# A change to a kernel

A Trainium2 kernel in raw Bass for eight cores. Each change is traced through the code before it is run; then its result is given, and at the end why.

## The inputs

From the reference program:

~~~python
kernel_name = 'mk_sandwich_d1_jaxref_1024_fbf93a'
def setup_inputs(seed: int = 0):
    np.random.seed(seed)
    _w = jnp.asarray
    def _L0_attn_setup():
        import jax, jax.numpy as jnp
        import numpy as np
        SHIFTS = (-32, -16, -4, -1, 1, 4, 16, 32)
        LN_EPS = 1e-05
        key = jax.random.key(seed)
        k_x, k_g, k_v, k_gm, k_bt = jax.random.split(key, 5)
        B, L, D = (4, 4096, 1024)
        n = len(SHIFTS) + 1
        scale = 1.0 / np.sqrt(D)
        x = jax.random.normal(k_x, (B, L, D), dtype=jnp.float32)
        gate_W = jax.random.normal(k_g, (n * D, D), dtype=jnp.float32) * scale
        value_W = jax.random.normal(k_v, (D, D), dtype=jnp.float32) * scale
        gamma = jnp.ones((D,), dtype=jnp.float32)
        beta = jnp.zeros((D,), dtype=jnp.float32)
        return {'x': x, 'gate_W': gate_W, 'value_W': value_W, 'gamma': gamma, 'beta': beta}
    _L0_attn_in = _L0_attn_setup()
    def _L0_ffn_setup():
        import jax, jax.numpy as jnp
        import numpy as np
        B, S, D_MODEL, D_HIDDEN = (4, 2048, 1024, 4096)
        def act_quant(x):
            scale = 127.0 / jnp.clip(jnp.max(jnp.abs(x), axis=-1, keepdims=True), 1e-05)
            return jnp.clip(jnp.round(x * scale), -128, 127) / scale
        def weight_quant(w):
            scale = 1.0 / jnp.clip(jnp.mean(jnp.abs(w)), 1e-05)
            return jnp.clip(jnp.round(w * scale), -1, 1) / scale
        def bit_linear(x, w):
            xq = x + jax.lax.stop_gradient(act_quant(x) - x)
            wq = w + jax.lax.stop_gradient(weight_quant(w) - w)
            return jnp.einsum('bsd,hd->bsh', xq, wq)
        def depthwise_conv1d(x_bcl, w, b):
            y = jax.lax.conv_general_dilated(x_bcl, w, window_strides=(1,), padding=[(1, 1)], dimension_numbers=('NCH', 'OIH', 'NCH'), feature_group_count=x_bcl.shape[1])
            return y + b[None, :, None]
        key = jax.random.key(seed)
        ks = jax.random.split(key, 5)
        lim1 = 1.0 / np.sqrt(D_MODEL)
        lim2 = 1.0 / np.sqrt(D_HIDDEN)
        limc = 1.0 / np.sqrt(3.0)
        return {'x': jax.random.normal(ks[0], (B, S, D_MODEL), dtype=jnp.float32), 'w1': jax.random.uniform(ks[1], (D_HIDDEN, D_MODEL), jnp.float32, -lim1, lim1), 'conv_w': jax.random.uniform(ks[2], (D_HIDDEN, 1, 3), jnp.float32, -limc, limc), 'conv_b': jax.random.uniform(ks[3], (D_HIDDEN,), jnp.float32, -limc, limc), 'w2': jax.random.uniform(ks[4], (D_MODEL, D_HIDDEN), jnp.float32, -lim2, lim2)}
    _L0_ffn_in = _L0_ffn_setup()
    _d = {
        "L0_attn_x": _L0_attn_in["x"],
        "L0_attn_gate_W": _L0_attn_in["gate_W"],
        "L0_attn_value_W": _L0_attn_in["value_W"],
        "L0_attn_gamma": _L0_attn_in["gamma"],
        "L0_attn_beta": _L0_attn_in["beta"],
        "L0_ffn_w1": _L0_ffn_in["w1"],
        "L0_ffn_conv_w": _L0_ffn_in["conv_w"],
        "L0_ffn_conv_b": _L0_ffn_in["conv_b"],
        "L0_ffn_w2": _L0_ffn_in["w2"],
    }
    _x0 = _d["L0_attn_x"]
    _d["L0_attn_x"] = jax.random.normal(jax.random.fold_in(jax.random.key(seed), 1), (4, 8192, 1024), dtype=_x0.dtype)
    del _x0
    return _d
~~~

## The kernel

This version passes the check below. Parts that the changes do not touch are left out, as marked.

~~~python
import contextlib
import numpy as np
import ml_dtypes
import concourse.bass as bass
import concourse.mybir as mybir
from concourse.bass_utils import run_bass_kernel_spmd
F32 = mybir.dt.float32
BF16 = mybir.dt.bfloat16
I16 = mybir.dt.int16
U16 = mybir.dt.uint16
F8 = mybir.dt.float8e4
ALU = mybir.AluOpType
AF = mybir.ActivationFunctionType
AX = mybir.AxisListType
B, SEQ, D = 4, 8192, 1024
DC = D // 128
H = 4096
HC = H // 128
NJ = 9
SHIFTS = [0, -32, -16, -4, -1, 1, 4, 16, 32]
LN_EPS = 1e-5
MAGIC = 1.5 * 2.0 ** 23
CT = 4096
NT = CT // 128
XR = CT + 128
HALO = NT
KR = CT + 16
V_ORDER = [HALO] + list(range(NT))
NV = len(V_ORDER)
NSTART = 10
GROUPS = [list(range(8)) + [HALO]] + [list(range(8 * g, 8 * g + 8)) for g in range(1, 4)]
V_POS = [list(range(NSTART))] + [[8 * g + 2 + i for i in range(8) if 8 * g + 2 + i < NV] for g in range(1, 4)]
NU = 10 * len(GROUPS)
STEPS = []
USTART = []
V_STEP = {}
G_STEP = {}
G_NUM = []
_q0 = 0
for _g, _tiles in enumerate(GROUPS):
    USTART.append(len(STEPS))
    for _k in V_POS[_g]:
# ... lines 43 to 46 left out
        for _i, _t in enumerate(_tiles):
# ... lines 48 to 50 left out
    _q0 += len(_tiles)
NS = len(STEPS)
USTART.append(NS)
NG = len(G_NUM)
NQ = NV
CHAIN_TILE = [t for tiles in GROUPS for t in tiles]
CHAIN_OF = {t: q for q, t in enumerate(CHAIN_TILE)}
ADDS = []
for _s in G_NUM:
    ADDS.append((ADDS[-1] if ADDS else 0) + (1 if STEPS[_s][2] else 0))
NACC = 17
SPACE = 7
LAST = [max(n for n in range(NG) if STEPS[G_NUM[n]][5] == q) for q in range(NQ)]
CSTART = [G_STEP[STEPS[G_NUM[n]][1], NJ - 1, 0] + 2 + SPACE * STEPS[G_NUM[n]][3] for n in LAST]
CHAIN_AT = {c: q for q, c in enumerate(CSTART)}
C_SQ_A, C_D1, C_D2, C_SQ_B, C_RES, C_OUT, C_SQ, C_MAX, C_X3, C_K3, C_KOUT = 2, 4, 6, 9, 12, 14, 15, 17, 21, 23, 25
LN_AT = {}
for _g in range(1, 4):
    for _i, _k in enumerate(V_POS[_g]):
        LN_AT[USTART[10 * (_g - 1)] + (12 if _g == 1 else 6) + 8 * _i] = _k
NW = 64
NWF = 4
ABS_AT = {92 + 3 * c // 2: c for c in range(NW)}
T_TOT = max(ABS_AT) + 4
QUANT_AT = {T_TOT + 7 + 7 * c // 4: c for c in range(NW)}
T_QEND = max(QUANT_AT)
F0 = NS
PER = [384] * 10 + [256]
NP = len(PER)
PT0 = [384 * p for p in range(NP)]
NTT = [n // 128 for n in PER]
LAG = 2
W1T = HC * NP
FT = HC * (NP + LAG)
TAIL = 12
def y_done(p, tt):
    return HC * (p + LAG) + (HC * tt + HC - 1) // NTT[p]
Y_TILES = [(p, tt) for p in range(NP) for tt in range(NTT[p])]
Y_AT = {y_done(p, tt): y for y, (p, tt) in enumerate(Y_TILES)}
def build_program():
    nc = bass.Bass("TRN2", target_bir_lowering=False)
    stack = contextlib.ExitStack()
    x_d = nc.dram_tensor("x_tm", [XR, D], F32, kind="ExternalInput").ap()
    gate_d = nc.dram_tensor("gate_prep", [NJ, 128, DC, D], F32, kind="ExternalInput").ap()
    value_d = nc.dram_tensor("value_prep", [128, DC, D], F32, kind="ExternalInput").ap()
    w1_d = nc.dram_tensor("w1_prep", [HC, 128, D], F32, kind="ExternalInput").ap()
    w2_d = nc.dram_tensor("w2_prep", [HC, 128, D], F32, kind="ExternalInput").ap()
    convw_d = nc.dram_tensor("conv_prep", [128, 3 * HC], F32, kind="ExternalInput").ap()
    convb_d = nc.dram_tensor("convb_prep", [128, HC], F32, kind="ExternalInput").ap()
    gamma_d = nc.dram_tensor("gamma_prep", [128, D], F32, kind="ExternalInput").ap()
    beta_d = nc.dram_tensor("beta_prep", [128, D], F32, kind="ExternalInput").ap()
    identf_d = nc.dram_tensor("identf", [128, 128], F32, kind="ExternalInput").ap()
    identb_d = nc.dram_tensor("identb", [128, 128], BF16, kind="ExternalInput").ap()
    onesf_d = nc.dram_tensor("onesf", [128, 128], F32, kind="ExternalInput").ap()
    mask_d = nc.dram_tensor("mask", [2, 1], F32, kind="ExternalInput").ap()
    out_d = nc.dram_tensor("out_tm", [CT, D], F32, kind="ExternalOutput").ap()
    v_d = nc.dram_tensor("v_dram", [XR, D], BF16, kind="Internal").ap()
    x1_d = nc.dram_tensor("x1_dram", [NT, 128, D], BF16, kind="Internal").ap()
    vw_d = nc.dram_tensor("vw_dram", [128, DC, D], BF16, kind="Internal").ap()
    gw_d = nc.dram_tensor("gw_dram", [NJ, 128, DC, D], BF16, kind="Internal").ap()
    x2_d = nc.dram_tensor("x2_dram", [CT, D], F32, kind="Internal").ap()
    k3_d = nc.dram_tensor("k3_dram", [KR, D], BF16, kind="Internal").ap()
    m1_d = nc.dram_tensor("m1_dram", [128, HC, D // 2], BF16, kind="Internal").ap()
    m2_d = nc.dram_tensor("m2_dram", [128, HC, D // 2], BF16, kind="Internal").ap()
    top = [17408]
    def alloc(name, shape, dtype, at=None):
        off = top[0] if at is None else at
        t = nc.alloc_sbuf_tensor_at(name, shape, dtype, offset=off)
        end = off + ((int(np.prod(shape[1:])) * mybir.dt.size(dtype) + 31) & ~31)
        if at is None:
            top[0] = end
        return t, off
    identf, _ = alloc("identf_s", [128, 128], F32)
    identb, _ = alloc("identb_s", [128, 128], BF16)
    onesf, _ = alloc("onesf_s", [128, 128], F32)
    convw, _ = alloc("convw_s", [128, 3 * HC], F32)
    cw, _ = alloc("cw_s", [128, 3 * HC], F32)
    convb, _ = alloc("convb_s", [128, HC], F32)
    mask, _ = alloc("mask_s", [2, 1], F32)
    exps, _ = alloc("exps_s", [128, 12], F32)
    nhalf, half, mone, magic = (exps[:, 3 * i:3 * i + 3] for i in range(4))
    st6, _ = alloc("st6", [128, 4, 12], F32)
    mv_v, _ = alloc("mv_v", [128, NV, 2], F32)
    mv_y, _ = alloc("mv_y", [128, NT, 2], F32)
# ... lines 135 to 138 left out
    hmx, _ = alloc("hmx", [128, NP, 3], F32)
    hM, _ = alloc("hM", [128, NP, 3], F32)
    hR, _ = alloc("hR", [128, NP, 3], F32)
    hS, _ = alloc("hS", [128, NP, 3], F32)
    c2, _ = alloc("c2", [128, NP, 3], F32)
    wpart, _ = alloc("wpart", [128, NW], F32)
    wsum, _ = alloc("wsum", [128, 2], F32)
    wtot, _ = alloc("wtot", [128, 2], F32)
    wmean, _ = alloc("wmean", [128, 2], F32)
    ws, _ = alloc("ws", [128, 2], F32)
    wq2, _ = alloc("wq2", [128, 1], F32)
    gamma, _ = alloc("gamma_s", [128, D], F32)
    beta, _ = alloc("beta_s", [128, D], F32)
    wf, wf_off = alloc("wf", [128, NWF, D], F32)
    gate_t, gate_off = alloc("gate_t", [128, 2, DC, D], BF16)
    x1T, x1_off = alloc("x1T", [128, 9, DC, 128], BF16)
    wq8, _ = alloc("wq8", [128, 4, D], F8)
    xv, xv_off = alloc("xv", [128, D], F32)
    x1b, _ = alloc("x1b", [128, D], BF16)
    hx, _ = alloc("hx", [128, DC, 2], BF16)
    acc, acc_off = alloc("acc", [128, NACC, D], F32)
    top[0] += 2304
    vr, vr_off = alloc("vr", [128, 6, D], BF16)
    gr, _ = alloc("gr", [128, 3, D], BF16)
    pr, _ = alloc("pr", [128, 3, D], BF16)
    xt, _ = alloc("xt", [128, 2, D], F32)
    sq, _ = alloc("sq", [128, D], F32)
    kb, _ = alloc("kb", [128, 2, D], BF16)
    mfin, _ = alloc("mfin", [128, 384], BF16)
    diag, _ = alloc("diag", [128, 3, 128], F32)
    junk, _ = alloc("junk", [128, D], BF16)
    assert top[0] <= 229376, top[0]
    m1_t, _ = alloc("m1_t", [128, HC, D], F8, at=wf_off)
    m2_t, _ = alloc("m2_t", [128, HC, D], F8, at=gate_off + 16384)
# ... lines 173 to 177 left out
    yt, _ = alloc("yt", [128, 2, D], F32, at=acc_off + 14 * 4096)
    cv, _ = alloc("cv", [128, 4, 384], F32, at=xv_off)
    abt, _ = alloc("abt", [128, 4, 384], U16, at=x1_off + 8 * 2048)
    mt, _ = alloc("mt", [128, 4, 384], BF16, at=x1_off + 8 * 2048 + 3072)
    ps = nc.alloc_psum_tensor("ps", [128, 8, 512], F32)
    def semaphore(n):
        return stack.enter_context(nc.semaphore(n))
    def semaphores(n, k):
        return [semaphore(f"{n}{i}") for i in range(k)]
    s_const, s_kpad, s_m2l, s_xv, s_x1s, s_gmb = (semaphore(n) for n in ("const", "kpad", "m2l", "xv", "x1s", "gmb"))
    s_val, s_xld, s_x1t, s_vst = semaphores("val", 4), semaphores("xld", 6), semaphores("x1t", 9), semaphores("vst", 3)
    s_vld, s_gld, s_gst, s_gsw = semaphores("vld", 6), semaphores("gld", 2), semaphores("gst", 2), semaphores("gsw", 2)
    s_wld, s_wst, s_xt = semaphores("wld", NWF), semaphores("wst", 4), semaphores("xt", 2)
    s_x2st, s_kst, s_m1l, s_k3w = semaphores("x2st", NACC), semaphores("kst", 2), semaphores("m1l", 2), semaphores("k3w", 2)
    s_out = semaphores("outst", 2)
    s_mm, s_wtp, s_w1, s_mtr, s_sbc, s_wmm = (semaphore(n) for n in ("mm", "wtp", "w1", "mtr", "sbc", "wmm"))
    s_ev, s_sqa, s_sqb, s_sqr, s_x3, s_rnd, s_wab, s_wtc, s_wrnd, s_tap, s_silu, s_yev = (
        semaphore(n) for n in ("ev", "sqa", "sqb", "sqr", "x3", "rnd", "wab", "wtc", "wrnd", "tap", "silu", "yev"))
    s_x1b, s_mvv, s_hx, s_bn, s_prod, s_add, s_d1, s_d2, s_p3, s_mx, s_k3 = (
        semaphore(n) for n in ("x1b", "mvv", "hx", "bn", "prod", "add", "d1", "d2", "p3", "mx", "k3"))
    s_wsum, s_wcl, s_wq8, s_st1, s_st2, s_and, s_max, s_fold, s_hmx, s_diag, s_qi, s_qc, s_mvy, s_yad = (
        semaphore(n) for n in ("wsum", "wcl", "wq8", "st1", "st2", "and", "max", "fold", "hmx", "diag", "qi", "qc", "mvy", "yad"))
    s_ini, s_pl, s_rv, s_na, s_nb, s_nc, s_ra, s_rb, s_ab, s_wsc, s_hS, s_yab = (
        semaphore(n) for n in ("ini", "pl", "rv", "na", "nb", "nc", "ra", "rb", "ab", "wsc", "hS", "yab"))
    def v_rows(t):
        return [(16, 0, 48), (CT + 32, 48, 128)] if t == HALO else [(64 + 128 * t, 0, 128)]
    def tile_p(t):
        return 2 if t == HALO else 128
    def token_rows(ap, t, shift):
        if t == HALO:
            return ap[63 + shift:64 + CT + shift + 1:CT + 1, :]
        return ap[64 + 128 * t + shift:192 + 128 * t + shift, :]
    def x1_slot(k):
        return 8 if k == 0 else (k - 1) % 9
    def x1t_done(k):
        return 16 * len([r for r in range(k + 1) if x1_slot(r) == x1_slot(k)])
    def gate_stationary(t, kc):
        return hx[:, kc, :] if t == HALO else x1T[:, t % 9, kc, :]
    def w_chunk(c):
        return w1_d[c] if c < HC else w2_d[c - HC]
    def m_chunk(c):
        return m1_d[:, c, :] if c < HC else m2_d[:, c - HC, :]
    def wld_done(c, second):
        return 16 * (c // NWF + 1 + (NW // NWF if second else 0))
    def vst_done(k):
        n = [0, 0, 0]
        for r in range(k + 1):
            n[V_STEP[r] % 3] += 32 if r == 0 else 16
        return list(enumerate(n))
    def v_needed(t, j):
        if t == HALO:
            return 1 if SHIFTS[j] > 0 else 0
        if SHIFTS[j] == 0:
            return t + 1
        return t + 1 if SHIFTS[j] < 0 or t == NT - 1 else t + 2
    def x2st_done(q):
        return 16 * len([r for r in range(q + 1) if r % NACC == q % NACC and CHAIN_TILE[r] != HALO])
    with nc.Block() as block:
        @block.sync
        def _(E):
            for k in range(NSTART):
                E.wait_ge(s_x1b, k + 1)
                if k == 9:
                    E.wait_ge(s_mm, 1)
                    E.wait_ge(s_hx, 1)
                E.dma_start_transpose(out=x1T[:, x1_slot(k)], in_=pr[:, k % 3, :]).then_inc(s_x1t[x1_slot(k)], 16)
            for o, i in ((identf[:], identf_d), (identb[:], identb_d), (onesf[:], onesf_d), (convw[:], convw_d),
                         (convb[:], convb_d), (mask[:], mask_d)):
                E.dma_start(out=o, in_=i).then_inc(s_const, 16)
            stored = [-1]
            def load_v(s):
                if s < NS and STEPS[s][0] == "g":
                    _, _, j, _, t, _, n = STEPS[s]
                    if n >= 6:
                        E.wait_ge(s_prod, n - 5)
                    k = v_needed(t, j)
                    if k > stored[0]:
                        for slot, value in vst_done(k):
                            E.wait_ge(s_vst[slot], value)
                        stored[0] = k
                    E.dma_start(out=vr[0:tile_p(t), n % 6, :], in_=token_rows(v_d, t, SHIFTS[j])).then_inc(s_vld[n % 6], 16)
            for tick in range(5, F0 + FT + TAIL):
                load_v(tick + 5)
                for u in range(10, NU):
                    if tick == USTART[u - 1] + 1:
                        E.wait_ge(s_mm, USTART[u - 1])
                        if u < 12:
                            E.wait_ge(s_gst[u % 2], 16 * 5)
                        E.wait_ge(s_gst[(u % 10) % 2], 16 * ((u % 10) // 2 + 1))
                        E.dma_start(out=gate_t[:, u % 2], in_=vw_d if u % 10 == 0 else gw_d[u % 10 - 1]).then_inc(s_gld[u % 2], 16)
                k = LN_AT.get(tick + 5)
                if k is not None:
                    if k > NSTART:
                        E.wait_ge(s_x1b, k)
                    E.dma_start(out=xv[:], in_=token_rows(x_d, V_ORDER[k], 0)).then_inc(s_xv, 16)
                for g in range(1, 4):
                    for i, k in enumerate(V_POS[g]):
                        if tick == G_STEP[g - 1, NJ - 1, i] + 2:
                            E.wait_ge(s_mm, G_STEP[g - 1, NJ - 1, i] + 1)
                            E.wait_ge(s_x1s, 16 * (k - NSTART + 1))
                            E.dma_start_transpose(out=x1T[:, x1_slot(k)], in_=x1_d[V_ORDER[k]]).then_inc(s_x1t[x1_slot(k)], 16)
                if tick == 30:
                    E.dma_start(out=gamma[:], in_=gamma_d).then_inc(s_gmb, 16)
                    E.dma_start(out=beta[:], in_=beta_d).then_inc(s_gmb, 16)
                q = CHAIN_AT.get(tick)
                if q is not None:
                    t = CHAIN_TILE[q]
                    if q >= 2:
                        E.wait_ge(s_p3, q - 1)
                    E.dma_start(out=xt[0:tile_p(t), q % 2, :], in_=token_rows(x_d, t, 0)).then_inc(s_xt[q % 2], 16)
                c = ABS_AT.get(tick + 5)
                if c is not None:
# ... lines 290 to 299 left out
                for k in range(2):
                    if tick == (T_QEND + 9, USTART[NU - 1] + 1)[k]:
                        for s in range(4):
                            E.wait_ge(s_wst[s], 16 * (NW // 4))
                        if k:
                            E.wait_ge(s_mm, USTART[NU - 1])
                        E.dma_start(out=m1_t[:, 16 * k:16 * k + 16, :].bitcast(BF16), in_=m1_d[:, 16 * k:16 * k + 16, :]).then_inc(s_m1l[k], 16)
                if tick == NS + 1:
                    E.wait_ge(s_mm, NS)
                    E.dma_start(out=m2_t[:].bitcast(BF16), in_=m2_d).then_inc(s_m2l, 16)
                for p in range(NP):
                    if tick == (F0 - 12 if p == 0 else F0 + HC * (p - 1) + 2):
# ... lines 312 to 314 left out
                        E.wait_ge(s_kst[1], 16 * ((q + 1) // 2))
                        E.wait_ge(s_kpad, 16)
                        if p == 0:
                            for r in (23, 24):
                                E.wait_ge(s_x2st[r % NACC], x2st_done(r))
                            E.wait_ge(s_k3, 25)
                        elif p == 1:
# ... lines 322 to 327 left out
                if y is not None:
# ... lines 329 to 333 left out
                    if y == 0:
                        for r in range(NQ):
                            if CHAIN_TILE[r] != HALO and r + NACC >= NQ:
                                E.wait_ge(s_x2st[r % NACC], x2st_done(r))
                    E.dma_start(out=xt[:, e % 2, :], in_=x2_d[128 * y:128 * y + 128, :]).then_inc(s_xt[e % 2], 16)
            for s in range(2):
                E.wait_ge(s_out[s], 16 * (NT // 2))
        @block.gpsimd
        def _(E):
            made = [0]
            def step(instr):
                instr.then_inc(s_pl, 1)
                made[0] += 1
                E.wait_ge(s_pl, made[0])
            def deviation(k):
                E.wait_ge(s_mvv, k + 1)
                step(E.tensor_scalar(cols["t0"][:, k:k + 1], mv_v[:, k, 1:2], LN_EPS, None, ALU.add))
                E.tensor_tensor(cols["rv"][:, k:k + 1], cols["t0"][:, k:k + 1], nhalf[:, 0:1], ALU.pow).then_inc(s_rv, 1)
            for k in range(4):
                E.dma_start(out=gate_t[:, 0, 2 * k:2 * k + 2, :], in_=value_d[:, 2 * k:2 * k + 2, :]).then_inc(s_val[k], 16)
            E.memset(nhalf, -0.5)
            E.memset(half, 0.5)
            E.memset(mone, -1.0)
            E.memset(magic, MAGIC).then_inc(s_ini, 1)
            E.wait_ge(s_ini, 1)
            E.dma_start(out=gate_t[:, 1], in_=gate_d[0]).then_inc(s_gsw[1], 16)
            for k in range(NSTART):
                deviation(k)
            for tick in range(5, F0 + FT + TAIL):
                for u in range(2, 10):
                    if tick == max(USTART[u - 1] + 1, 5):
                        E.wait_ge(s_mm, USTART[u - 1])
                        E.wait_ge(s_gst[u % 2], 16 * (u // 2))
                        E.dma_start(out=gate_t[:, u % 2], in_=gate_d[u - 1]).then_inc(s_gsw[u % 2], 16)
                if tick == 20:
                    E.wait_ge(s_const, 16 * 6)
                k = LN_AT.get(tick - 1)
                if k is not None:
                    deviation(k)
                q = CHAIN_AT.get(tick)
                if q is not None:
                    P = tile_p(CHAIN_TILE[q])
# ... lines 376 to 378 left out
                if q is not None:
                    P = tile_p(CHAIN_TILE[q])
# ... lines 381 to 384 left out
                if q is not None:
                    P = tile_p(CHAIN_TILE[q])
# ... lines 387 to 389 left out
                if q is not None:
                    P = tile_p(CHAIN_TILE[q])
# ... lines 392 to 396 left out
                if q is not None:
                    P = tile_p(CHAIN_TILE[q])
# ... lines 399 to 401 left out
                if q is not None:
                    P = tile_p(CHAIN_TILE[q])
# ... lines 404 to 407 left out
                if q is not None:
                    P = tile_p(CHAIN_TILE[q])
# ... lines 410 to 447 left out
        def _(E):
            sets = [0]
            freed = {}
            def stats(src, P):
                s = sets[0]
                if s - 4 in freed:
                    E.wait_ge(*freed[s - 4])
                E.bn_stats(st6[0:P, s % 4, 0:6], src(0))
                E.bn_stats(st6[0:P, s % 4, 6:12], src(1)).then_inc(s_bn, 1)
                sets[0] += 1
                return s
            def aggr(s, out, P, sem, count):
                E.wait_ge(s_bn, s + 1)
                E.bn_aggr(out, st6[0:P, s % 4, :]).then_inc(sem, 1)
                freed[s] = (sem, count)
            def make_x1b(k, out, x):
                E.wait_ge(s_rv, k + 1)
                E.tensor_scalar(out, x, mv_v[:, k, 0:1], cols["rv"][:, k:k + 1], ALU.subtract, ALU.mult).then_inc(s_x1b, 1)
            def start_x1b(k):
                if k >= 3:
                    E.wait_ge(s_x1t[x1_slot(k - 3)], x1t_done(k - 3))
                make_x1b(k, pr[:, k % 3, :], acc[:, k % 6, :])
            for k in range(NSTART):
                E.wait_ge(s_xld[k % 6], 16 * (k // 6 + 1) + (16 if k % 6 == 0 else 0))
                s = stats(lambda h: acc[:, k % 6, 512 * h:512 * h + 512], 128)
                if k:
                    start_x1b(k - 1)
                aggr(s, mv_v[:, k, :], 128, s_mvv, k + 1)
                if k == 6:
                    E.wait_ge(s_x1t[8], 16)
                    E.tensor_copy(hx[:], x1T[:, 8, :, 47:81:33]).then_inc(s_hx, 1)
            start_x1b(NSTART - 1)
            E.wait_ge(s_x1b, NSTART)
            y_held = {}
            v_held = {}
            for tick in range(F0 + FT + TAIL):
                f = tick - F0
                if tick < NS and STEPS[tick][0] == "g":
                    _, _, j, _, t, q, n = STEPS[tick]
                    P = tile_p(t)
                    E.wait_ge(s_ev, tick + 1)
                    E.wait_ge(s_vld[n % 6], 16 * (n // 6 + 1))
                    if j == 0:
                        if q >= NACC:
                            E.wait_ge(s_x2st[q % NACC], x2st_done(q - NACC))
                            E.wait_ge(s_k3, q - NACC + 1)
                        E.tensor_tensor(acc[0:P, q % NACC, :], gr[0:P, tick % 3, :], vr[0:P, n % 6, :], ALU.mult).then_inc(s_prod, 1)
                    else:
                        if n >= 3:
                            E.wait_ge(s_add, ADDS[n - 3])
                        if j == 1 and t == 0:
                            for k in range(NSTART - 3, NSTART):
                                E.wait_ge(s_x1t[x1_slot(k)], x1t_done(k))
                        E.tensor_tensor(pr[0:P, n % 3, :], gr[0:P, tick % 3, :], vr[0:P, n % 6, :], ALU.mult).then_inc(s_prod, 1)
                if 0 <= f < W1T:
                    hc, n = f % HC, PER[f // HC]
                    E.wait_ge(s_tap, f + 1)
                    E.scalar_tensor_tensor(cv[:, f % 4, 0:n], ps[:, 4 + f % 3, 1:n + 1], cw[:, 3 * hc + 1:3 * hc + 2], cv[:, f % 4, 0:n],
                                           ALU.mult, ALU.add).then_inc(s_st1, 1)
                if 1 <= tick <= NS and STEPS[tick - 1][0] == "g" and STEPS[tick - 1][2]:
                    _, _, _, _, t, q, m = STEPS[tick - 1]
                    P = tile_p(t)
                    E.wait_ge(s_prod, m + 1)
                    if ADDS[m] > 1:
                        E.wait_ge(s_add, ADDS[m] - 1)
# ... lines 513 to 515 left out
                    else:
                        E.tensor_tensor(acc[0:P, q % NACC, :], acc[0:P, q % NACC, :], pr[0:P, m % 3, :], ALU.add).then_inc(s_add, 1)
                if 1 <= f <= W1T:
                    i = f - 1
# ... lines 520 to 536 left out
                if q is not None:
                    P = tile_p(CHAIN_TILE[q])
# ... lines 539 to 544 left out
                if q is not None:
                    P = tile_p(CHAIN_TILE[q])
# ... lines 547 to 551 left out
                if q is not None:
                    P = tile_p(CHAIN_TILE[q])
# ... lines 554 to 558 left out
                if q is not None:
                    P = tile_p(CHAIN_TILE[q])
# ... lines 561 to 563 left out
                if q is not None:
                    P = tile_p(CHAIN_TILE[q])
                    E.wait_ge(s_rnd, q + 1)
                    if q >= 2:
                        E.wait_ge(s_kst[q % 2], 16 * (q // 2))
                        if q == 2:
                            E.wait_ge(s_kpad, 16)
                    E.tensor_scalar(kb[0:P, q % 2, :], acc[0:P, q % NACC, :], MAGIC, cols["scm"][0:P, q:q + 1], ALU.subtract, ALU.mult).then_inc(s_k3, 1)
                if tick == T_TOT - 1:
                    E.wait_ge(s_wab, NW)
# ... lines 574 to 586 left out
                if f >= 7 and r % 4 == 0 and p < NP:
# ... lines 588 to 590 left out
                    if b == 0:
                        if p == 0:
                            E.wait_ge(s_wq8, NW)
                            for s in range(4):
                                E.wait_ge(s_wst[s], 16 * (NW // 4))
                            E.wait_ge(s_mm, NS)
                        else:
                            E.wait_ge(s_fold, 2 * p)
                        E.tensor_scalar(mt[:, :, 0:n].bitcast(U16), piece, 0x7fff, None, ALU.bitwise_and).then_inc(s_and, 1)
# ... lines 600 to 633 left out
                if f >= 44 and p < NP and r < 17:
# ... lines 635 to 640 left out
                    elif r < 16:
# ... lines 642 to 645 left out
                        piece = hs[p % 3][:, 4 * b:4 * b + 4, 0:n]
                        E.tensor_tensor(piece.bitcast(I16), piece, ps[:, 7:8, 0:n].broadcast_to([128, 4, n]), ALU.mult).then_inc(s_qi, 1)
                y = Y_AT.get(f - 2)
                if y is not None:
# ... lines 650 to 661 left out
        def _(E):
            junked = []
            def store_v(s):
                k = STEPS[s][1]
                E.wait_ge(s_ev, s + 1)
                for r, lo, hi in v_rows(V_ORDER[k]):
                    E.dma_start(out=v_d[r:r + hi - lo, :], in_=gr[lo:hi, s % 3, :]).then_inc(s_vst[s % 3], 16)
            def load_x(k):
                if k < NSTART:
                    s = k % 6
                    if k >= 6:
                        E.wait_ge(s_x1b, k - 5)
                    for r, lo, hi in v_rows(V_ORDER[k]):
                        E.dma_start(out=acc[lo:hi, s, :], in_=x_d[r:r + hi - lo, :]).then_inc(s_xld[s], 16)
            for k in range(NSTART):
                load_x(k)
            E.wait_ge(s_ini, 1)
            for tick in range(F0 + FT + TAIL):
                f = tick - F0
                if tick == T_TOT:
                    E.wait_ge(s_wtp, 1)
                    u = 2 * (tick % 4)
                    E.copy(wtot[:], ps[:, u, 0:2]).then_inc(s_wtc, 1)
                if tick < NS:
                    s = tick
                    u = 2 * (s % 4)
                    E.wait_ge(s_mm, s + 1)
                    if s >= 3:
                        if STEPS[s - 3][0] == "v":
                            E.wait_ge(s_vst[s % 3], vst_done(STEPS[s - 3][1])[s % 3][1])
                        else:
                            E.wait_ge(s_prod, STEPS[s - 3][6] + 1)
                    if STEPS[s][0] == "v":
                        E.activation(gr[:, s % 3, :], ps[:, u:u + 2, :], AF.Copy).then_inc(s_ev, 1)
                    else:
                        P = tile_p(STEPS[s][4])
                        E.activation(gr[0:P, s % 3, :], ps[0:P, u:u + 2, :], AF.Sigmoid).then_inc(s_ev, 1)
                if 1 <= tick <= NS and STEPS[tick - 1][0] == "v":
                    store_v(tick - 1)
                for u in range(10):
                    if tick == USTART[u] + 3:
                        if u:
                            E.wait_ge(s_gsw[u % 2], 16 * ((u + 1) // 2))
                        else:
                            for k in range(4):
                                E.wait_ge(s_val[k], 16)
                        E.dma_start(out=gw_d[u - 1] if u else vw_d, in_=gate_t[:, u % 2]).then_inc(s_gst[u % 2], 16)
                k = LN_AT.get(tick - 5)
                if k is not None:
                    E.wait_ge(s_x1b, k + 1)
                    E.dma_start(out=x1_d[V_ORDER[k]], in_=x1b[:]).then_inc(s_x1s, 16)
                if 0 <= f < W1T:
                    hc, n = f % HC, PER[f // HC]
# ... lines 715 to 751 left out
                if q is not None:
                    P = tile_p(CHAIN_TILE[q])
# ... lines 754 to 760 left out
                if q is not None:
                    P = tile_p(CHAIN_TILE[q])
# ... lines 763 to 774 left out
                if q is not None:
                    P = tile_p(CHAIN_TILE[q])
# ... lines 777 to 782 left out
                if q is not None:
                    P = tile_p(CHAIN_TILE[q])
# ... lines 785 to 792 left out
                if q is not None:
# ... lines 794 to 799 left out
                    if q == 0:
                        E.dma_start(out=k3_d[CT + 2:KR, :], in_=kb[0:KR - CT - 2, 0, :]).then_inc(s_kpad, 16)
                y = Y_AT.get(f - 6)
                if y is not None:
# ... lines 804 to 816 left out
        @block.tensor
        def _(E):
            for s in range(NS):
                u = 2 * (s % 4)
                if s >= 4:
                    E.wait_ge(s_ev, s - 3)
                unit = max(v for v in range(NU) if USTART[v] <= s)
                if s == USTART[unit]:
                    if unit >= 10:
                        E.wait_ge(s_gld[unit % 2], 16 * ((unit - 10) // 2 + 1))
                    elif unit:
                        E.wait_ge(s_gsw[unit % 2], 16 * ((unit + 1) // 2))
                if s == T_TOT:
                    E.wait_ge(s_const, 16 * 6)
                    E.wait_ge(s_wsum, 1)
                    E.matmul(ps[:, u, 0:2], onesf[:], wsum[:], start=True, stop=True).then_inc(s_wtp, 1)
                    E.wait_ge(s_wtc, 1)
                if STEPS[s][0] == "v":
                    k = STEPS[s][1]
                    E.wait_ge(s_x1t[x1_slot(k)], x1t_done(k))
                    for kc in range(DC):
                        if s == 0 and kc % 2 == 0:
                            E.wait_ge(s_val[kc // 2], 16)
                        for h in range(2):
                            mm = E.matmul(ps[:, u + h, :], x1T[:, x1_slot(k), kc, :], gate_t[:, unit % 2, kc, 512 * h:512 * h + 512],
                                          start=(kc == 0), stop=(kc == DC - 1))
                    mm.then_inc(s_mm, 1)
                else:
                    t = STEPS[s][4]
                    P = tile_p(t)
                    if s == G_STEP[0, 0, 8]:
                        E.wait_ge(s_hx, 1)
                    for kc in range(DC):
                        for h in range(2):
                            mm = E.matmul(ps[0:P, u + h, :], gate_stationary(t, kc), gate_t[:, unit % 2, kc, 512 * h:512 * h + 512],
                                          start=(kc == 0), stop=(kc == DC - 1))
                    mm.then_inc(s_mm, 1)
            E.wait_ge(s_ev, NS - 2)
            for f in range(FT):
                if f < W1T:
                    p, hc = divmod(f, HC)
# ... lines 858 to 864 left out
                    for kc in range(DC):
                        mm = E.matmul(ps[:, 4 + f % 3, 0:w], m1_t[:, hc, 128 * kc:128 * kc + 128], k3w[p % 2][:, kc, 0:w],
                                      start=(kc == 0), stop=(kc == DC - 1))
                    mm.then_inc(s_w1, 1)
                p, r = divmod(f - 39, HC)
                if f >= 39 and r == 0 and p < NP:
                    E.wait_ge(s_fold, 2 * p + 2)
                    if p:
                        E.wait_ge(s_qi, 8 * p)
                    else:
                        E.wait_ge(s_ev, NS)
                    for tt in range(NTT[p]):
                        mm = E.transpose(ps[:, 7, 64 * tt:64 * tt + 64].bitcast(BF16), mfin[:, 128 * tt:128 * tt + 128], identb[:])
                    mm.then_inc(s_mtr, 1)
                p, r = divmod(f - 43, HC)
                if f >= 43 and r == 0 and p < NP:
                    E.wait_ge(s_diag, p + 1)
                    for tt in range(NTT[p]):
                        mm = E.matmul(ps[:, 7, 128 * tt:128 * tt + 128], onesf[:], diag[:, tt, :], start=True, stop=True)
                    mm.then_inc(s_sbc, 1)
                p, hc = divmod(f, HC)
                p -= LAG
                if p >= 0:
                    for s in range(hc * NTT[p], (hc + 1) * NTT[p]):
                        tt, kc = divmod(s, HC)
                        y = sum(NTT[:p]) + tt
                        u = 2 * (y % 2)
                        if kc == 0:
                            if y == 0:
                                E.wait_ge(s_ev, NS)
                                E.wait_ge(s_m2l, 16)
                            if y >= 2:
                                E.wait_ge(s_yev, y - 1)
                        if tt == 0 and kc % 4 == 0:
                            E.wait_ge(s_qc, 8 * p + kc // 4 + 1)
                        for h in range(2):
                            mm = E.matmul(ps[:, u + h, :], hs[p % 3][:, kc, 128 * tt:128 * tt + 128], m2_t[:, kc, 512 * h:512 * h + 512],
                                          start=(kc == 0), stop=(kc == HC - 1))
                        if kc == HC - 1:
                            mm.then_inc(s_wmm, 1)
    stack.close()
    return nc
# ... lines 907 to 917 left out
        identf=np.eye(128, dtype=np.float32),
        identb=np.eye(128).astype(ml_dtypes.bfloat16),
        onesf=np.ones((128, 128), dtype=np.float32))
    in_maps = []
    for core in range(8):
# ... lines 923 to 941 left out
    for core in range(len(core_ids)):
# ... lines 943 to 946 left out
~~~

## The check

Each version is built for the chip and then run in the instruction-level simulator with its race detector on. The run must end, and the outputs must be finite and agree with the reference within bounds. A version can fail by a data race, a semaphore race, a deadlock, NaN or inf, wrong values, a read of memory that it has not written, or a refusal by the build. The simulator fills memory that was never written with NaN and refuses most reads of bytes that still belong to an earlier tile. The race detector takes semaphore waits and drains, with what follows from them, as order. Queue order serves between TensorE's matmuls and transposes, except in the row-tile case below; on another engine it does not order a compute instruction's write after an earlier compute instruction's read, whatever the distance. It also counts as data races, when nothing orders them, two engines on one PSUM bank and 32-partition quadrant, reads included; two matmuls from different row tiles of one tiling mode into one bank and quadrant; and two Pool instructions in which different Q7 cores both read or both write the same 16 partitions, the cores being counted from each operand's start partition. A wait on an engine's compute instruction covers its earlier compute instructions. Most reads of SBUF or PSUM bytes last written under another tensor's name are refused, padding included.

## Change 1, to the kernel above

~~~diff
--- before.py
+++ after.py
@@ -51,6 +51,38 @@
     _q0 += len(_tiles)
 NS = len(STEPS)
 USTART.append(NS)
+TP_BEFORE = {0: [0, 1, 2]}
+for _k in range(3, NSTART):
+    TP_BEFORE[_k - 2] = [_k]
+for _g in range(1, 4):
+    for _i, _k in enumerate(V_POS[_g]):
+        _s = G_STEP[_g - 1, NJ - 1, _i + 2] if _i < 6 else USTART[10 * _g] + _i - 6
+        TP_BEFORE.setdefault(_s, []).append(_k)
+P_NUM = {}
+T_NUM = {}
+VR_NUM = {}
+VR_USER = []
+_p = 0
+for _s in range(NS):
+    for _k in TP_BEFORE.get(_s, ()):
+        T_NUM[_k] = _p
+        _p += 1
+        if _k >= NSTART:
+            VR_NUM["t", _k] = len(VR_USER)
+            VR_USER.append(("t", _k))
+    P_NUM[_s] = _p
+    _p += 1
+    if STEPS[_s][0] == "g":
+        VR_NUM["g", _s] = len(VR_USER)
+        VR_USER.append(("g", _s))
+NPS = _p
+P_OFF = (2 - NPS) % 4
+def bank(p):
+    return 2 * ((p + P_OFF) % 4)
+def steps_done(s):
+    return P_NUM[s - 1] + 1
+def tiles_done(k):
+    return T_NUM[k] + 1
 NG = len(G_NUM)
 NQ = NV
 CHAIN_TILE = [t for tiles in GROUPS for t in tiles]
@@ -184,8 +216,8 @@
         return stack.enter_context(nc.semaphore(n))
     def semaphores(n, k):
         return [semaphore(f"{n}{i}") for i in range(k)]
-    s_const, s_kpad, s_m2l, s_xv, s_x1s, s_gmb = (semaphore(n) for n in ("const", "kpad", "m2l", "xv", "x1s", "gmb"))
-    s_val, s_xld, s_x1t, s_vst = semaphores("val", 4), semaphores("xld", 6), semaphores("x1t", 9), semaphores("vst", 3)
+    s_const, s_idb, s_kpad, s_m2l, s_xv, s_x1s, s_gmb = (semaphore(n) for n in ("const", "idb", "kpad", "m2l", "xv", "x1s", "gmb"))
+    s_val, s_xld, s_vst = semaphores("val", 4), semaphores("xld", 6), semaphores("vst", 3)
     s_vld, s_gld, s_gst, s_gsw = semaphores("vld", 6), semaphores("gld", 2), semaphores("gst", 2), semaphores("gsw", 2)
     s_wld, s_wst, s_xt = semaphores("wld", NWF), semaphores("wst", 4), semaphores("xt", 2)
     s_x2st, s_kst, s_m1l, s_k3w = semaphores("x2st", NACC), semaphores("kst", 2), semaphores("m1l", 2), semaphores("k3w", 2)
@@ -209,8 +241,9 @@
         return ap[64 + 128 * t + shift:192 + 128 * t + shift, :]
     def x1_slot(k):
         return 8 if k == 0 else (k - 1) % 9
-    def x1t_done(k):
-        return 16 * len([r for r in range(k + 1) if x1_slot(r) == x1_slot(k)])
+    def vr_free(m):
+        kind, at = VR_USER[m]
+        return (s_mm, tiles_done(at)) if kind == "t" else (s_prod, STEPS[at][6] + 1)
     def gate_stationary(t, kc):
         return hx[:, kc, :] if t == HALO else x1T[:, t % 9, kc, :]
     def w_chunk(c):
@@ -235,32 +268,34 @@
     with nc.Block() as block:
         @block.sync
         def _(E):
-            for k in range(NSTART):
-                E.wait_ge(s_x1b, k + 1)
-                if k == 9:
-                    E.wait_ge(s_mm, 1)
-                    E.wait_ge(s_hx, 1)
-                E.dma_start_transpose(out=x1T[:, x1_slot(k)], in_=pr[:, k % 3, :]).then_inc(s_x1t[x1_slot(k)], 16)
-            for o, i in ((identf[:], identf_d), (identb[:], identb_d), (onesf[:], onesf_d), (convw[:], convw_d),
+            E.dma_start(out=identb[:], in_=identb_d).then_inc(s_idb, 16)
+            for o, i in ((identf[:], identf_d), (onesf[:], onesf_d), (convw[:], convw_d),
                          (convb[:], convb_d), (mask[:], mask_d)):
                 E.dma_start(out=o, in_=i).then_inc(s_const, 16)
             stored = [-1]
             def load_v(s):
+                for k in TP_BEFORE.get(s, ()):
+                    if k >= NSTART:
+                        m = VR_NUM["t", k]
+                        E.wait_ge(*vr_free(m - 6))
+                        E.wait_ge(s_x1s, 16 * (k - NSTART + 1))
+                        E.dma_start(out=vr[:, m % 6, :], in_=x1_d[V_ORDER[k]]).then_inc(s_vld[m % 6], 16)
                 if s < NS and STEPS[s][0] == "g":
-                    _, _, j, _, t, _, n = STEPS[s]
-                    if n >= 6:
-                        E.wait_ge(s_prod, n - 5)
+                    _, _, j, _, t, _, _ = STEPS[s]
+                    m = VR_NUM["g", s]
+                    if m >= 6:
+                        E.wait_ge(*vr_free(m - 6))
                     k = v_needed(t, j)
                     if k > stored[0]:
                         for slot, value in vst_done(k):
                             E.wait_ge(s_vst[slot], value)
                         stored[0] = k
-                    E.dma_start(out=vr[0:tile_p(t), n % 6, :], in_=token_rows(v_d, t, SHIFTS[j])).then_inc(s_vld[n % 6], 16)
+                    E.dma_start(out=vr[0:tile_p(t), m % 6, :], in_=token_rows(v_d, t, SHIFTS[j])).then_inc(s_vld[m % 6], 16)
             for tick in range(5, F0 + FT + TAIL):
                 load_v(tick + 5)
                 for u in range(10, NU):
                     if tick == USTART[u - 1] + 1:
-                        E.wait_ge(s_mm, USTART[u - 1])
+                        E.wait_ge(s_mm, steps_done(USTART[u - 1]))
                         if u < 12:
                             E.wait_ge(s_gst[u % 2], 16 * 5)
                         E.wait_ge(s_gst[(u % 10) % 2], 16 * ((u % 10) // 2 + 1))
@@ -270,12 +305,6 @@
                     if k > NSTART:
                         E.wait_ge(s_x1b, k)
                     E.dma_start(out=xv[:], in_=token_rows(x_d, V_ORDER[k], 0)).then_inc(s_xv, 16)
-                for g in range(1, 4):
-                    for i, k in enumerate(V_POS[g]):
-                        if tick == G_STEP[g - 1, NJ - 1, i] + 2:
-                            E.wait_ge(s_mm, G_STEP[g - 1, NJ - 1, i] + 1)
-                            E.wait_ge(s_x1s, 16 * (k - NSTART + 1))
-                            E.dma_start_transpose(out=x1T[:, x1_slot(k)], in_=x1_d[V_ORDER[k]]).then_inc(s_x1t[x1_slot(k)], 16)
                 if tick == 30:
                     E.dma_start(out=gamma[:], in_=gamma_d).then_inc(s_gmb, 16)
                     E.dma_start(out=beta[:], in_=beta_d).then_inc(s_gmb, 16)
@@ -302,10 +331,10 @@
                         for s in range(4):
                             E.wait_ge(s_wst[s], 16 * (NW // 4))
                         if k:
-                            E.wait_ge(s_mm, USTART[NU - 1])
+                            E.wait_ge(s_mm, steps_done(USTART[NU - 1]))
                         E.dma_start(out=m1_t[:, 16 * k:16 * k + 16, :].bitcast(BF16), in_=m1_d[:, 16 * k:16 * k + 16, :]).then_inc(s_m1l[k], 16)
                 if tick == NS + 1:
-                    E.wait_ge(s_mm, NS)
+                    E.wait_ge(s_mm, steps_done(NS))
                     E.dma_start(out=m2_t[:].bitcast(BF16), in_=m2_d).then_inc(s_m2l, 16)
                 for p in range(NP):
                     if tick == (F0 - 12 if p == 0 else F0 + HC * (p - 1) + 2):
@@ -356,17 +385,18 @@
             E.memset(mone, -1.0)
             E.memset(magic, MAGIC).then_inc(s_ini, 1)
             E.wait_ge(s_ini, 1)
-            E.dma_start(out=gate_t[:, 1], in_=gate_d[0]).then_inc(s_gsw[1], 16)
             for k in range(NSTART):
                 deviation(k)
+                if k == 4:
+                    E.dma_start(out=gate_t[:, 1], in_=gate_d[0]).then_inc(s_gsw[1], 16)
             for tick in range(5, F0 + FT + TAIL):
                 for u in range(2, 10):
                     if tick == max(USTART[u - 1] + 1, 5):
-                        E.wait_ge(s_mm, USTART[u - 1])
+                        E.wait_ge(s_mm, steps_done(USTART[u - 1]))
                         E.wait_ge(s_gst[u % 2], 16 * (u // 2))
                         E.dma_start(out=gate_t[:, u % 2], in_=gate_d[u - 1]).then_inc(s_gsw[u % 2], 16)
                 if tick == 20:
-                    E.wait_ge(s_const, 16 * 6)
+                    E.wait_ge(s_const, 16 * 5)
                 k = LN_AT.get(tick - 1)
                 if k is not None:
                     deviation(k)
@@ -465,7 +495,7 @@
                 E.tensor_scalar(out, x, mv_v[:, k, 0:1], cols["rv"][:, k:k + 1], ALU.subtract, ALU.mult).then_inc(s_x1b, 1)
             def start_x1b(k):
                 if k >= 3:
-                    E.wait_ge(s_x1t[x1_slot(k - 3)], x1t_done(k - 3))
+                    E.wait_ge(s_mm, tiles_done(k - 3))
                 make_x1b(k, pr[:, k % 3, :], acc[:, k % 6, :])
             for k in range(NSTART):
                 E.wait_ge(s_xld[k % 6], 16 * (k // 6 + 1) + (16 if k % 6 == 0 else 0))
@@ -473,8 +503,8 @@
                 if k:
                     start_x1b(k - 1)
                 aggr(s, mv_v[:, k, :], 128, s_mvv, k + 1)
-                if k == 6:
-                    E.wait_ge(s_x1t[8], 16)
+                if k == 4:
+                    E.wait_ge(s_ev, tiles_done(0))
                     E.tensor_copy(hx[:], x1T[:, 8, :, 47:81:33]).then_inc(s_hx, 1)
             start_x1b(NSTART - 1)
             E.wait_ge(s_x1b, NSTART)
@@ -485,20 +515,20 @@
                 if tick < NS and STEPS[tick][0] == "g":
                     _, _, j, _, t, q, n = STEPS[tick]
                     P = tile_p(t)
-                    E.wait_ge(s_ev, tick + 1)
-                    E.wait_ge(s_vld[n % 6], 16 * (n // 6 + 1))
+                    m = VR_NUM["g", tick]
+                    E.wait_ge(s_ev, steps_done(tick + 1))
+                    E.wait_ge(s_vld[m % 6], 16 * (m // 6 + 1))
                     if j == 0:
                         if q >= NACC:
                             E.wait_ge(s_x2st[q % NACC], x2st_done(q - NACC))
                             E.wait_ge(s_k3, q - NACC + 1)
-                        E.tensor_tensor(acc[0:P, q % NACC, :], gr[0:P, tick % 3, :], vr[0:P, n % 6, :], ALU.mult).then_inc(s_prod, 1)
+                        E.tensor_tensor(acc[0:P, q % NACC, :], gr[0:P, tick % 3, :], vr[0:P, m % 6, :], ALU.mult).then_inc(s_prod, 1)
                     else:
                         if n >= 3:
                             E.wait_ge(s_add, ADDS[n - 3])
                         if j == 1 and t == 0:
-                            for k in range(NSTART - 3, NSTART):
-                                E.wait_ge(s_x1t[x1_slot(k)], x1t_done(k))
-                        E.tensor_tensor(pr[0:P, n % 3, :], gr[0:P, tick % 3, :], vr[0:P, n % 6, :], ALU.mult).then_inc(s_prod, 1)
+                            E.wait_ge(s_mm, tiles_done(NSTART - 1))
+                        E.tensor_tensor(pr[0:P, n % 3, :], gr[0:P, tick % 3, :], vr[0:P, m % 6, :], ALU.mult).then_inc(s_prod, 1)
                 if 0 <= f < W1T:
                     hc, n = f % HC, PER[f // HC]
                     E.wait_ge(s_tap, f + 1)
@@ -593,7 +623,7 @@
                             E.wait_ge(s_wq8, NW)
                             for s in range(4):
                                 E.wait_ge(s_wst[s], 16 * (NW // 4))
-                            E.wait_ge(s_mm, NS)
+                            E.wait_ge(s_mm, steps_done(NS))
                         else:
                             E.wait_ge(s_fold, 2 * p)
                         E.tensor_scalar(mt[:, :, 0:n].bitcast(U16), piece, 0x7fff, None, ALU.bitwise_and).then_inc(s_and, 1)
@@ -663,7 +693,7 @@
             junked = []
             def store_v(s):
                 k = STEPS[s][1]
-                E.wait_ge(s_ev, s + 1)
+                E.wait_ge(s_ev, steps_done(s + 1))
                 for r, lo, hi in v_rows(V_ORDER[k]):
                     E.dma_start(out=v_d[r:r + hi - lo, :], in_=gr[lo:hi, s % 3, :]).then_inc(s_vst[s % 3], 16)
             def load_x(k):
@@ -673,19 +703,27 @@
                         E.wait_ge(s_x1b, k - 5)
                     for r, lo, hi in v_rows(V_ORDER[k]):
                         E.dma_start(out=acc[lo:hi, s, :], in_=x_d[r:r + hi - lo, :]).then_inc(s_xld[s], 16)
-            for k in range(NSTART):
+            for k in range(4):
                 load_x(k)
             E.wait_ge(s_ini, 1)
+            E.activation(junk[:, 0:1], exps[:, 0:1], AF.Sigmoid)
             for tick in range(F0 + FT + TAIL):
                 f = tick - F0
                 if tick == T_TOT:
                     E.wait_ge(s_wtp, 1)
-                    u = 2 * (tick % 4)
+                    u = bank(P_NUM[tick])
                     E.copy(wtot[:], ps[:, u, 0:2]).then_inc(s_wtc, 1)
+                for k in TP_BEFORE.get(tick, ()):
+                    E.wait_ge(s_mm, tiles_done(k))
+                    if k == 9:
+                        E.wait_ge(s_hx, 1)
+                    E.activation(x1T[:, x1_slot(k)], ps[:, bank(T_NUM[k]), :].bitcast(BF16).rearrange("p (c t) -> p c t", t=128),
+                                 AF.Copy).then_inc(s_ev, 1)
+                    load_x(k + 4)
                 if tick < NS:
                     s = tick
-                    u = 2 * (s % 4)
-                    E.wait_ge(s_mm, s + 1)
+                    u = bank(P_NUM[s])
+                    E.wait_ge(s_mm, steps_done(s + 1))
                     if s >= 3:
                         if STEPS[s - 3][0] == "v":
                             E.wait_ge(s_vst[s % 3], vst_done(STEPS[s - 3][1])[s % 3][1])
@@ -817,9 +855,26 @@
         @block.tensor
         def _(E):
             for s in range(NS):
-                u = 2 * (s % 4)
-                if s >= 4:
-                    E.wait_ge(s_ev, s - 3)
+                for k in TP_BEFORE.get(s, ()):
+                    p = T_NUM[k]
+                    if k == 0:
+                        E.wait_ge(s_idb, 16)
+                    if p >= 4:
+                        E.wait_ge(s_ev, p - 3)
+                    if k < NSTART:
+                        E.wait_ge(s_x1b, k + 1)
+                        row = pr[:, k % 3, :]
+                    else:
+                        m = VR_NUM["t", k]
+                        E.wait_ge(s_vld[m % 6], 16 * (m // 6 + 1))
+                        row = vr[:, m % 6, :]
+                    tp = ps[:, bank(p), :].bitcast(BF16)
+                    for kc in range(DC):
+                        mm = E.transpose(tp[:, 128 * kc:128 * kc + 128], row[:, 128 * kc:128 * kc + 128], identb[:])
+                    mm.then_inc(s_mm, 1)
+                u = bank(P_NUM[s])
+                if P_NUM[s] >= 4:
+                    E.wait_ge(s_ev, P_NUM[s] - 3)
                 unit = max(v for v in range(NU) if USTART[v] <= s)
                 if s == USTART[unit]:
                     if unit >= 10:
@@ -827,13 +882,13 @@
                     elif unit:
                         E.wait_ge(s_gsw[unit % 2], 16 * ((unit + 1) // 2))
                 if s == T_TOT:
-                    E.wait_ge(s_const, 16 * 6)
+                    E.wait_ge(s_const, 16 * 5)
                     E.wait_ge(s_wsum, 1)
                     E.matmul(ps[:, u, 0:2], onesf[:], wsum[:], start=True, stop=True).then_inc(s_wtp, 1)
                     E.wait_ge(s_wtc, 1)
                 if STEPS[s][0] == "v":
                     k = STEPS[s][1]
-                    E.wait_ge(s_x1t[x1_slot(k)], x1t_done(k))
+                    E.wait_ge(s_ev, tiles_done(k))
                     for kc in range(DC):
                         if s == 0 and kc % 2 == 0:
                             E.wait_ge(s_val[kc // 2], 16)
@@ -851,7 +906,7 @@
                             mm = E.matmul(ps[0:P, u + h, :], gate_stationary(t, kc), gate_t[:, unit % 2, kc, 512 * h:512 * h + 512],
                                           start=(kc == 0), stop=(kc == DC - 1))
                     mm.then_inc(s_mm, 1)
-            E.wait_ge(s_ev, NS - 2)
+            E.wait_ge(s_ev, NPS - 2)
             for f in range(FT):
                 if f < W1T:
                     p, hc = divmod(f, HC)
@@ -872,7 +927,7 @@
                     if p:
                         E.wait_ge(s_qi, 8 * p)
                     else:
-                        E.wait_ge(s_ev, NS)
+                        E.wait_ge(s_ev, NPS)
                     for tt in range(NTT[p]):
                         mm = E.transpose(ps[:, 7, 64 * tt:64 * tt + 64].bitcast(BF16), mfin[:, 128 * tt:128 * tt + 128], identb[:])
                     mm.then_inc(s_mtr, 1)
@@ -891,7 +946,7 @@
                         u = 2 * (y % 2)
                         if kc == 0:
                             if y == 0:
-                                E.wait_ge(s_ev, NS)
+                                E.wait_ge(s_ev, NPS)
                                 E.wait_ge(s_m2l, 16)
                             if y >= 2:
                                 E.wait_ge(s_yev, y - 1)
~~~

### Trace

1. The hunks in order.
 - Tables: `TP_BEFORE`, `P_NUM`, `T_NUM`, `VR_NUM`, `VR_USER`, `P_OFF`, `bank`, `steps_done`, `tiles_done`.
 - Semaphores: `s_x1t` is removed and `s_idb` added.
 - `vr_free` replaces `x1t_done`.
 - Sync: DMA transposes are removed, identb gets its own load, and `load_v` also loads x1 rows into `vr`. The s_mm waits are renumbered.
 - Pool: the `gate_d[0]` load moves after deviation 4, and the const count becomes 5.
 - Vector: pr, hx, ev and vld waits change.
 - Scalar: four initial loads, a Sigmoid into `junk`, and evictions from PSUM into `x1T`.
 - Tensor: transposes into `bank(p)` and renumbered waits.

2. Numbering. Step 0 has tiles 0, 1, 2 in front, so T_NUM = 0, 1, 2 and P_NUM[0] = 3. Step 1 has tile 3: T 4, P 5. This goes on to step 7 with tile 9: T 16, P 17. Steps 8 and 9 have P 18 and 19. The tiles are 10 + 8 + 8 + 7 = 33 and the steps 33·10 = 330, so NPS = 363 and P_OFF = 3. Does the count on s_mm and s_ev follow p? TensorE and ScalarE both run `TP_BEFORE.get(s)` and then the step, one increment each, and `s_wtp`/`s_wtc` are separate. Each p therefore ends with count p+1, as `steps_done` and `tiles_done` say. steps_done(330) = 363.

3. PSUM. Slot p uses `2*((p+3)%4)`. A transpose fills 8·128 bf16 = 2048 bytes, exactly one bank. TensorE waits `s_ev >= p-3`, meaning eviction of p-4, the last user of the pair. Could the FFN collide at the end? p = 362 gives banks 2 and 3, 361 gives 0 and 1, 360 gives 6 and 7, 359 gives 4 and 5. The wait `NPS - 2` = 361 covers p ≤ 360, so banks 4 to 6 are free for FFN matmuls. Bank 7 and the y banks wait for NPS. At T_TOT = 92+94+4 = 190 both engines use `bank(P_NUM[190])`, and the step's matmuls follow s_wtc.

4. Operand legality. `E.transpose(tp[...], row[...], identb[:])` has bf16 in, identity and out, the form already used in bank 7. The Trainium skill says a 2-byte transpose with unit step and even aligned runs puts each element at its own address, and does not accumulate. ScalarE may read bf16 from PSUM at element alignment; only narrow PSUM writes are restricted, and this eviction writes SBUF. Output [128, 8, 128] matches the rearranged view. Element [p, c, t] is row t, column 128c+p, which is the usual transposed layout. `_prep_inputs` is left out, so its side of the layout is not shown.

5. Prologue: is there a cycle? ScalarE loads x 0 to 3. VectorE at k=1 makes x1b 0, TensorE transposes tile 0 after s_idb, and ScalarE evicts (s_ev 1) and issues load 4. VectorE k=4 does stats 4, then `start_x1b(3)` needing s_mm 1, then the hx copy needing s_ev 1. Loads 5 and 6 follow evictions 1 and 2. Step 0 needs s_val and s_ev 1 only. Load 7 comes at tick 1 after tile 3, which needs x1b 4, made at k=4. VectorE k=7 needs load 7 and, for x1b 6, s_mm 5. Load 8 follows tile 4, and load 9 tile 5 at tick 3, which needs x1b 6, made at k=6. x1b 9 needs tiles_done(6) = 11, long before tile 9. No cycle; loads 10 and up are cut by `if k < NSTART`.

6. Prologue buffers. acc slot 0 is reloaded by x 6 after `s_x1b >= 1`, and stats 0 precedes x1b 0. Its xld count is 48, since HALO has two DMAs. `pr[k%3]` is rewritten only after the transpose of k-3. The first j=1 product waits tiles_done(9) = 17, which covers all transposes out of pr.

7. x1T slot 8: tile 9 overwrites HALO. Its readers are hx, covered by `s_hx`, and step 0, covered by s_mm 17. For k ≥ 10 with index i, the slot held tile 8(g-1)+i, last read at `G_STEP[g-1, 8, i]`. The new transpose stands at i+2, or at the first two v steps for i = 6, 7, and ScalarE waits for it, so earlier TensorE reads are done. The v step of i=7 is USTART+7, its transpose is before USTART+1. V_POS[3] has seven entries, so i ends at 6. Group 0's index 7 exists. TensorE waits `s_ev, tiles_done(k)` at each v step, which also covers later gate matmuls.

8. vr ring. m counts transposes and g steps in the order `load_v` issues them. Each load waits the reader of m-6: s_mm for a transpose, s_prod n+1 for a product. The first "t" has dozens of users before it, so m-6 is valid. Each slot gets one DMA per use, hence `16*(m//6+1)`. A 2-row HALO load cannot leave stale rows for a transpose, since the t load fills 128 rows.

9. Could sync be held too long? With a t and a g on every step, m-6 is the user of step s-3, while sync is at tick s-5. Sync at tick τ therefore waits at most for step τ+2. The xv and printed weight loads lead by five ticks; gate loads issue at USTART[u-1]+1 and are needed at least eight steps later. x1 rows: group 0's i=5 is stored at about tick 12+40+5 = 57 and loaded for step 89; i=6 of a later group is stored at +59 and loaded at +75. No cycle shows.

10. junk Sigmoid. It reads exps column 0 after s_ini, whose increment on Pool's last memset covers the first. `junked` does not record this write; does a later ScalarE write to junk race? Tile 0's eviction follows it with s_ev, TensorE waits s_ev 1 before step 0, and ScalarE waits s_mm 4. That chain orders it ahead of all later junk use, which lies in left-out lines of the tick loop.

11. Constants. Five DMAs remain on s_const; both printed waits are 16*5. identb is covered by s_idb on TensorE, its printed user. gate_t[:, 1] is loaded after deviation 4, which needs only s_mvv 5; unit 1 waits gsw 16. A hidden wait on s_const or s_x1t cannot be checked.

12. Overlays. m2_t covers x1T slots 0 to 7 and its load waits steps_done(NS); mt in slot 8's area waits the same count. Evictions into x1T precede the TensorE reads counted, so they are ordered too.

13. No fault was met. The riskiest new access is ScalarE's eviction into a reused x1T slot; `E.wait_ge(s_mm, tiles_done(k))`, with `s_hx` for k=9, closes it. The remaining risk is in left-out lines. The forecast is a pass.

Verdict before the run: it passes the check (chance of passing: 87 in 100).

### Result

The version passed the check. It also gave the right result on a Trainium2 chip.

## Why change 1 passed

A near version failed with a data race:

~~~text
PsumBankConflict: PSUM bank conflict (core 0): Activation READ(ps) and the earlier PE WRITE(ps) both use PSUM bank 4, partitions 0-31, and nothing orders them: the earlier instruction is PE instruction #5552 and engine Activation is only synchronized with PE instructions through #5545.
Prior Instruction I-19013 :  PE Matmult out=[dt.float32@ps_set+2048:[[4096, 128], [1, 386]]] in=[dt.bfloat16@k3w0_116_set+2400:[[3200, 128], [1, 386]], dt.float8e4@m1_t_111_set+768:[[32768, 128], [1, 128]]] start_tensor_calc=False stop_tensor_calc=False tile_size=(128, 128) tile_position=(0, 0) 
[cut]
~~~

From that version to this one (the hunks that bear on the fault; 4 others are left out):

~~~diff
--- before.py
+++ after.py
@@ -79,4 +77,7 @@
         VR_USER.append(("g", _s))
 NPS = _p
+P_OFF = (2 - NPS) % 4
+def bank(p):
+    return 2 * ((p + P_OFF) % 4)
 def steps_done(s):
     return P_NUM[s - 1] + 1
@@ -711,5 +712,5 @@
                 if tick == T_TOT:
                     E.wait_ge(s_wtp, 1)
-                    u = 2 * (P_NUM[tick] % 4)
+                    u = bank(P_NUM[tick])
                     E.copy(wtot[:], ps[:, u, 0:2]).then_inc(s_wtc, 1)
                 for k in TP_BEFORE.get(tick, ()):
@@ -717,10 +718,10 @@
                     if k == 9:
                         E.wait_ge(s_hx, 1)
-                    E.activation(x1T[:, x1_slot(k)], ps[:, 2 * (T_NUM[k] % 4), :].bitcast(BF16).rearrange("p (c t) -> p c t", t=128),
+                    E.activation(x1T[:, x1_slot(k)], ps[:, bank(T_NUM[k]), :].bitcast(BF16).rearrange("p (c t) -> p c t", t=128),
                                  AF.Copy).then_inc(s_ev, 1)
                     load_x(k + 4)
                 if tick < NS:
                     s = tick
-                    u = 2 * (P_NUM[s] % 4)
+                    u = bank(P_NUM[s])
                     E.wait_ge(s_mm, steps_done(s + 1))
                     if s >= 3:
@@ -868,9 +869,9 @@
                         E.wait_ge(s_vld[m % 6], 16 * (m // 6 + 1))
                         row = vr[:, m % 6, :]
-                    tp = ps[:, 2 * (p % 4), :].bitcast(BF16)
+                    tp = ps[:, bank(p), :].bitcast(BF16)
                     for kc in range(DC):
                         mm = E.transpose(tp[:, 128 * kc:128 * kc + 128], row[:, 128 * kc:128 * kc + 128], identb[:])
                     mm.then_inc(s_mm, 1)
-                u = 2 * (P_NUM[s] % 4)
+                u = bank(P_NUM[s])
                 if P_NUM[s] >= 4:
                     E.wait_ge(s_ev, P_NUM[s] - 3)
~~~

The place where it could most easily have broken is the hand-over from the attention steps to the FFN in PSUM. The added transposes raise the number of PSUM slots to 363 (33 tiles + 330 steps). TensorE starts the FFN after `E.wait_ge(s_ev, NPS - 2)`, which leaves the last two slots, 361 and 362, possibly still being read by ScalarE. The FFN writes `ps[:, 4 + f % 3, 0:w]`, so banks 4, 5 and 6.

`P_OFF = (2 - NPS) % 4` is 3, and `bank(p)` puts slot 361 on banks 0 and 1 and slot 362 on banks 2 and 3; slot 360, on 6 and 7, is covered by the wait. Bank 7 and the first y write wait for `NPS`.

The near version used `2 * (P_NUM[s] % 4)`: slot 362 falls on 362 % 4 = 2, banks 4 and 5. Its message shows exactly that: an Activation READ and an earlier PE WRITE into k3w·m1_t output (`ps_set+2048`), both on PSUM bank 4, with nothing ordering them. The message does not name the slot, but its counts do: 33·8 transposes, 330·16 matmuls and the one matmul at `T_TOT` make 5545 TensorE instructions. Activation had therefore waited for the last matmul of the last step and for nothing after it, and #5552 is the seventh FFN matmul (f = 0, kc = 6). The reader is the eviction of slot 362. The rule that two engines may not meet unordered on one bank and quadrant comes from the message and the Trainium skill's PSUM page.

The trace in hindsight. Step 3 decided it: it worked out that slots 361 and 362 land on banks 0 to 3 and that `NPS - 2` covers the rest, which is the point at which the near version failed. Step 13 ranked the x1T eviction as riskiest instead.

Step 5 is false where it says "Load 7 comes at tick 1 after tile 3, which needs x1b 4, made at k=4": tile 3 waits `s_x1b` 4, which is x1b index 3, made at k=4, so only the label slips if index is meant. The count reading is right. The same slip stands in "tile 5 at tick 3, which needs x1b 6, made at k=6": tile 5 waits `s_x1b` 6, which is index 5, and x1b 6 is made at k=7, as the same step says.

Step 9 is false where it says that gate loads "are needed at least eight steps later". A load issued at `USTART[u - 1] + 1` is needed at `USTART[u]`, which is seven steps later behind a unit of eight steps and six behind the seven v steps of the last group. The conclusion stands, because the load waits only for steps before `USTART[u - 1]` and for gate stores issued at earlier ticks.

Step 12 is false where it puts `mt` in slot 8's area. Slot 8 ends at `x1_off + 9 * 2048`, and `mt` begins 1024 bytes past that, inside `wq8`, whose users its `s_wq8` and `s_wst` waits cover. It is `abt` that lies over slot 8, and its writer is in left-out lines.

Steps 4, 10 and 11 rested partly on left-out lines (`_prep_inputs`, later junk use, hidden waits); the pass and the correct chip result settle those doubts.

To carry over. When a change adds users to a rotating set of PSUM banks, recompute which banks the last unawaited slots hold and compare them with the banks the next phase writes first.
